# A change to a kernel

A Trainium2 kernel in Tile for eight cores. Each change is traced through the code before it is run; then its result is given, and at the end why.

## The inputs

From the reference program:

~~~python
kernel_name = 'mk_adaln_d1_jaxref_r8_61d2ea'
~~~

The reference program's inputs, by name, type and shape, before any split over the cores:

~~~text
L0_attn_x: bfloat16 [4, 512, 128]
L0_attn_Wd_q_w: bfloat16 [128, 64]
L0_attn_Wd_q_b: bfloat16 [64]
L0_attn_Wu_q_w: bfloat16 [64, 128]
L0_attn_Wu_q_b: bfloat16 [128]
L0_attn_Wq_r_w: bfloat16 [64, 128]
L0_attn_Wq_r_b: bfloat16 [128]
L0_attn_Wk_r_w: bfloat16 [128, 128]
L0_attn_Wk_r_b: bfloat16 [128]
L0_attn_Wd_kv_w: bfloat16 [128, 64]
L0_attn_Wd_kv_b: bfloat16 [64]
L0_attn_Wu_k_w: bfloat16 [64, 128]
L0_attn_Wu_k_b: bfloat16 [128]
L0_attn_Wu_v_w: bfloat16 [64, 128]
L0_attn_Wu_v_b: bfloat16 [128]
L0_attn_Wo_w: bfloat16 [128, 128]
L0_attn_Wo_b: bfloat16 [128]
L0_ffn_Wg: bfloat16 [128, 8]
L0_ffn_W1: bfloat16 [8, 128, 512]
L0_ffn_b1: bfloat16 [8, 512]
L0_ffn_W2: bfloat16 [8, 512, 128]
L0_ffn_b2: bfloat16 [8, 128]
L0_c: bfloat16 [4, 128]
L0_wmod: bfloat16 [128, 768]
~~~

## The kernel

This version passes the check below.

~~~python
from contextlib import ExitStack
import numpy as np
import concourse.bass as bass
from concourse import mybir
from concourse.libnrt import PhysicalAddress, get_dma_mask_from_physical, logical_to_physical_core_id
F32, BF, F16, I32 = mybir.dt.float32, mybir.dt.bfloat16, mybir.dt.float16, mybir.dt.int32
ALU = mybir.AluOpType
ACT = mybir.ActivationFunctionType
AX = mybir.AxisListType
GROUP = [list(range(8))]
D, S, NQ, H, HD, E, FF = 128, 512, 256, 16, 8, 8, 512
TOPK = 512
NT = 64
SLACK = 0.125
SAFE = 80.0
FOLDED = (1, 3, 5, 7)
WARM1, WARM2 = 10, 0
def input_shard_spec():
    return {"L0_attn_x": (("core_a", "core_b"), None, None), "L0_c": (("core_a", "core_b"), None)}
def _consts():
    import ml_dtypes
    p = np.arange(128)
    hb = (p[:, None] // 8 == p[None, :] // 8).astype(float)
    oz = np.zeros((128, 4, 32))
    for r in range(4):
        oz[:, r, 8 * r : 8 * r + 8] = 1
    drop = np.eye(128) - (p[:, None] == 127)
    c16 = np.concatenate([hb, oz.reshape(128, 128), drop], 1).astype(np.float16)
    rmask = ((p[:, None] // 8) % 4 == np.arange(4)[None]).astype(np.float32)
    hmask = (p[:, None] // 8 == np.arange(16)[None]).astype(np.float32)
    c32 = np.concatenate([rmask, hmask], 1).astype(np.float32)
    pos = np.arange(S, dtype=np.float32)
    ang = pos * np.float32(1.0 / 64)
    cs, sn = np.cos(ang), np.sin(ang)
    rope = np.stack([cs - 1, cs - 1, -sn, sn])
    rope = rope.astype(np.float32)
    rope = np.ascontiguousarray(rope.reshape(4, 2, 128, 2).transpose(0, 1, 3, 2)).reshape(4, S)
    sel = np.zeros((4, 32))
    sel[0, 0] = sel[1, 1] = sel[2, 0] = sel[3, 1] = 1
    iota = np.repeat(np.arange(1, NT + 1)[:, None], 8, 1).reshape(1, -1)
    iota = np.broadcast_to(iota, (128, NT * 8)).astype(ml_dtypes.bfloat16)
    return c16, c32, rope, sel.astype(np.float16), iota
def kernel(tc, ins, outs):
    nc = tc.nc
    pe, act, dve, pool, sp = nc.tensor, nc.scalar, nc.vector, nc.gpsimd, nc.sync
    A = {k[len("L0_") :]: v for k, v in ins.items()}
    out = outs[0]
    c16_h, c32_h, rope_h, sel_h, iota_h = _consts()
    c16_d = nc.inline_tensor(c16_h, name="k_c16")
    c32_d = nc.inline_tensor(c32_h, name="k_c32")
    rope_d = nc.inline_tensor(rope_h, name="k_rope")
    sel_d = nc.inline_tensor(sel_h, name="k_sel")
    iota_d = nc.inline_tensor(iota_h, name="k_iota")
    row = lambda ap: ap[:].rearrange("(o n) -> o n", o=1)
    with ExitStack() as es:
        sb = es.enter_context(tc.sbuf_pool(name="sb", bufs=1))
        def T(shape, dt, name):
            return sb.tile(shape, dt, name=name)
        region = ExitStack()
        region.enter_context(tc.manual_schedule())
        col = lambda ap: ap[:].rearrange("(n o) -> n o", o=1)
        xt = T([128, 4, 128], BF, "xt")
        sp.dma_start(out=xt[:].rearrange("p (h n) d -> p h n d", h=2), in_=A["attn_x"][0].rearrange("(h p n) d -> p h n d", p=128, n=2))
        act.preload_act_table_set("natural_log_exp_and_others")
        wmod = T([128, 768], BF, "wmod")
        act.dma_start(out=wmod[:], in_=A["wmod"][:, :])
        wq2 = T([64, 2, 128], BF, "wq2")
        act.dma_start(out=wq2[:, 1, :], in_=A["attn_Wu_q_w"][:, :])
        ident = T([128, 128], F16, "ident")
        pool.memset(ident[:], 0.0)
        pool.affine_select(out=ident[:], in_=ident[:], pattern=[[-1, 128]], compare_op=ALU.not_equal, fill=1.0, base=0, channel_multiplier=1)
        ccol = T([128, 1], BF, "ccol")
        bdc = T([128, 1], BF, "bdc")
        bcol = T([128, 4], BF, "bcol")
        with nc.allow_non_contiguous_dma(reason="single columns"):
            pool.dma_start(out=ccol[:], in_=A["c"][:, :].rearrange("o d -> d o"))
            pool.dma_start(out=bdc[0:64, :], in_=col(A["attn_Wd_q_b"]))
            for i, k in enumerate(("Wq_r_b", "Wu_q_b", "Wu_v_b", "Wk_r_b")):
                pool.dma_start(out=bcol[:, i : i + 1], in_=col(A["attn_" + k]))
                if i == 1:
                    pool.dma_start(out=bdc[64:128, :], in_=col(A["attn_Wd_kv_b"]))
        b1x = T([128, 3, FF], BF, "b1x")
        last = T([1, 128], F16, "last")
        ones16 = T([128, 128], F16, "ones16")
        dve.memset(ones16[:], 1.0)
        eps = T([128, 1], F32, "eps")
        dve.memset(eps[:], 1e-5)
        onesb = T([128, 256], BF, "onesb")
        dve.memset(onesb[:], 1.0)
        brw = T([128, 3, 128], BF, "brw")
        dve.memset(brw[:, 0, :], 1.0078125 / TOPK / NT)
        dve.memset(brw[:, 1, :], -1.359375 / 2048 / NT)
        dve.memset(brw[:, 2, :], 1.359375 / 2048)
        dve.memset(b1x[:], 0.0)
        wd = T([128, 128], BF, "wd")
        sp.dma_start(out=wd[:, 0:64], in_=A["attn_Wd_q_w"][:, :])
        sp.dma_start(out=wd[:, 64:128], in_=A["attn_Wd_kv_w"][:, :])
        wkv = T([128, 2, 128], BF, "wkv")
        sp.dma_start(out=wkv[64:128, 0, :], in_=A["attn_Wu_k_w"][:, :])
        wkr = T([128, 128], BF, "wkr")
        sp.dma_start(out=wkr[:], in_=A["attn_Wk_r_w"][:, :])
        sp.dma_start(out=wq2[:, 0, :], in_=A["attn_Wq_r_w"][:, :])
        sp.dma_start(out=wkv[64:128, 1, :], in_=A["attn_Wu_v_w"][:, :])
        c32 = T([128, 20], F32, "c32")
        sp.dma_start(out=c32[:], in_=c32_d[:, :])
        rmask, hmask = c32[:, 0:4], c32[:, 4:20]
        c16 = T([128, 384], F16, "c16")
        sp.dma_start(out=c16[:], in_=c16_d[:, :])
        hb, oz, drop = c16[:, 0:128], c16[:, 128:256], c16[:, 256:384]
        rope = T([4, S], F32, "rope")
        sp.dma_start(out=rope[:], in_=rope_d[:, :])
        sel = T([4, 32], F16, "sel")
        sp.dma_start(out=sel[:], in_=sel_d[:, :])
        wo = T([128, 128], BF, "wo")
        sp.dma_start(out=wo[:], in_=A["attn_Wo_w"][:, :])
        bo = T([1, 128], BF, "bo")
        sp.dma_start(out=bo[:], in_=row(A["attn_Wo_b"]))
        w1 = T([128, E, FF], BF, "w1")
        w2 = T([128, E, 4, 128], BF, "w2")
        b1e = T([1, FF], BF, "b1e")
        sp.dma_start(out=b1e[:], in_=A["ffn_b1"][7:8, :])
        sp.dma_start(out=b1x[127:128], in_=A["ffn_b1"][1:6:2, :].rearrange("(o e) f -> o e f", o=1))
        b1r = T([32, 128], BF, "b1r")
        sp.dma_start(out=b1r[:], in_=A["ffn_b1"][:, :].rearrange("e (c f) -> (e c) f", f=128))
        for i in range(2):
            e = slice(4 * i, 4 * i + 4)
            sp.dma_start(out=w1[:, e, :], in_=A["ffn_W1"][e].rearrange("e d f -> d e f"))
        for i in range(2):
            e = slice(4 * i, 4 * i + 4)
            sp.dma_start(out=w2[:, e], in_=A["ffn_W2"][e].rearrange("e (c p) h -> p e c h", p=128))
        wg = T([128, E], BF, "wg")
        sp.dma_start(out=wg[:], in_=A["ffn_Wg"][:, :])
        b2 = T([E, 128], BF, "b2")
        sp.dma_start(out=b2[:], in_=A["ffn_b2"][:, :])
        iota = T([128, NT, 8], BF, "iota")
        sp.dma_start(out=iota[:].rearrange("p a b -> p (a b)"), in_=iota_d[:, :])
        pid_pool = nc.gpsimd.partition_id()
        off_pool = nc.gpsimd.snap((pid_pool % 2) * NQ)
        nhalf_pool = nc.gpsimd.snap((pid_pool % 2) * 2)
        xof = T([128, 2, 128], F32, "xof")
        hr = T([128, NQ], F16, "hr")
        w1x = T([128, E, FF], F16, "w1x")
        mx1 = T([128, 128], F16, "mx1")
        vz = T([128, 4, H, 32], F16, "vz")
        KT = T([128, S], F16, "KT")
        QM = T([128, 4, NQ], F16, "QM")
        KT0 = T([32, S], F16, "KT0")
        QM0 = T([32, NQ], F16, "QM0")
        modc = T([128, 4], F32, "modc")
        gab = T([128, 2, 128], F16, "gab")
        wog = T([128, 128], F16, "wog")
        bog = T([1, 128], F16, "bog")
        b2g = T([128, 128], F16, "b2g")
        w2g = T([128, E, 4, 128], F16, "w2g")
        b1c = T([128, 32], F32, "b1c")
        flag = T([1, 1], I32, "flag")
        attnT = T([128, NQ], F16, "attnT")
        MM = dict(skip_group_check=True)
        bq = T([128, 1], F32, "bq")
        gr = T([128, 256], F32, "gr")
        bvc = T([128, 1], F16, "bvc")
        zbs = T([128, 1], F16, "zbs")
        sa16 = T([128, 1], F16, "sa16")
        zk = T([128, 4], F16, "zk")
        z4 = T([128, 4], F16, "z4")
        ropeq = T([4, NQ], F32, "ropeq")
        scc = T([128, 128], F16, "scc")
        hT = T([128, S], F16, "hT")
        wkc = T([128, 128], F16, "wkc")
        wqc = T([128, 132], F16, "wqc")
        wvc = T([128, 128], F16, "wvc")
        sq = T([128, S + NQ], BF, "sq")
        og = T([128, 8, 256], BF, "og")
        qf = T([128, NQ], F16, "qf")
        attn = ExitStack()
        pA = attn.enter_context(tc.psum_pool(name="pA", bufs=1))
        nd = pA.tile([128, 512], F32, name="nd")
        aux = pA.tile([128, 512], F32, name="aux")
        num, den = nd[:, 0:NQ], nd[:, NQ : 2 * NQ]
        pools = {}
        ppool = attn.enter_context(tc.sbuf_pool(name="pp", bufs=5))
        SC = lambda g: (pools["p1"] if g % 2 else pA).tile([128, 1536], F32, name="sc")
        units = [(4 * j + r, half) for r in (1, 2, 3, 0) for half in range(2) for j in (1, 2, 3, 0)]
        groups = [units[i : i + 3] for i in range(0, len(units), 3)]
        first = set()
        def scores(g, fill=512):
            us, sc = groups[g], SC(g)
            if fill:
                pe.matmul(sc[:, 0:fill], lhsT=ident[:], rhs=hT[:, 0:fill], start=True, stop=True, **MM)
            for t in range(2):
                for i, (h, half) in enumerate(us):
                    j, r = h // 4, h % 4
                    kt = 2 * half + t
                    kk, qq = (KT[32 * j : 32 * j + 32], QM[32 * j : 32 * j + 32, r, :]) if h else (KT0, QM0[:])
                    pe.matmul(sc[:, 512 * i + 256 * t : 512 * i + 256 * t + 256], lhsT=kk[:, 128 * kt : 128 * kt + 128], rhs=qq, start=True, stop=True, tile_position=(32 * j, 0), **MM)
            return sc
        pts, pss = {}, {}
        def exps(g, sc):
            w = 512 * len(groups[g])
            pt = ppool.tile([128, 1536], BF, name="pt")
            act.activation(pt[:, 0:w], sc[:, 0:w], ACT.Exp, scale=1.0 / 12)
            pts[g] = pt
        def sums(g):
            n = len(groups[g])
            ps = ppool.tile([128, 3, NQ], BF, name="ps")
            pv = pts[g][:, 0 : 512 * n].rearrange("p (i t q) -> p i t q", i=n, t=2)
            dve.tensor_tensor(ps[:, 0:n, :], pv[:, :, 0, :], pv[:, :, 1, :], ALU.add)
            pss[g] = ps
        def values(b, part):
            for k, which in (((0, 0), (1, 0)), ((0, 1),))[part]:
                for u in range(4 * b, 4 * b + 4):
                    (h, half), (g, i) = units[u], divmod(u, 3)
                    j, r = h // 4, h % 4
                    kt = 2 * half + k
                    st_ = j not in first
                    first.add(j)
                    lhsT, rhs, dst = (vz[:, kt, h, :], pts[g][:, 512 * i + 256 * k : 512 * i + 256 * k + 256], num) if which == 0 else (oz[:, 32 * r : 32 * r + 32], pss[g][:, i, :], den)
                    pe.matmul(dst[32 * j : 32 * j + 32, :], lhsT=lhsT, rhs=rhs, start=st_, stop=b == 7, tile_position=(0, 32 * j), **MM)
        with tc.psum_pool(name="p0", bufs=1) as p0:
            pid_pe = nc.tensor.partition_id()
            off_pe = nc.tensor.snap((pid_pe % 2) * NQ)
            B = [p0.tile([128, 512], F32, name=f"B{i}") for i in range(3)]
            wdp, wqp, wkp, wvp = B[0][:, 0:128], B[0][:, 256:388], aux[:, 256:384], B[0][:, 0:128]
            modp, bqp, zbp, bvp = B[1][:, 0:4], B[1][:, 8:9], B[1][:, 9:10], B[0][:, 400:401]
            htp = [nd[:, 0:256], B[2][:, 0:256]]
            ktp, qtp, vp = [B[2][:, 0:256], nd[:, 0:256]], aux[:, 0:256], aux
            pe.matmul(B[0][:, 401:402], lhsT=ident[:], rhs=ident[:, 0:1], start=True, stop=True, **MM)
            dum0 = SC(0)
            def keep(n):
                for _ in range(n):
                    pe.matmul(dum0[:, 0:256], lhsT=ident[:], rhs=onesb[:], start=True, stop=True, **MM)
            keep(10)
            sce = T([128, 1], F32, "sce")
            act.activation(sce[:], ccol[:], ACT.Exp, scale=-1.0)
            st = T([128, 4, 6], F32, "st")
            mv = T([128, 4, 2], F32, "mv")
            scr = T([128, 1], F32, "scr")
            ccf = T([128, 1], F32, "ccf")
            scf = T([128, 1], F32, "scf")
            sc1 = T([128, 1], F16, "sc1")
            agg = lambda n: dve.bn_aggr(mv[:, n, :], st[:, n, :])
            dve.bn_stats(st[:, 0, :], xt[:, 0, :])
            dve.bn_stats(st[:, 1, :], xt[:, 1, :])
            agg(0)
            dve.bn_stats(st[:, 2, :], xt[:, 2, :])
            agg(1)
            dve.bn_stats(st[:, 3, :], xt[:, 3, :])
            agg(2)
            dve.tensor_copy(ccf[:], ccol[:])
            agg(3)
            dve.tensor_scalar(sce[:], sce[:], 1.0, None, ALU.add)
            pe.matmul(wdp, lhsT=wd[:], rhs=ident[:], start=True, stop=True, **MM)
            keep(2)
            wdT = T([128, 128], F16, "wdT")
            lnv = T([128, 4], F32, "lnv")
            act.activation(lnv[:], mv[:, :, 1], ACT.Ln, bias=eps[:], scale=1.0)
            rs = T([128, 4], F32, "rs")
            act.activation(rs[:], lnv[:], ACT.Exp, scale=-0.5)
            act.activation(wdT[:], wdp, ACT.Copy)
            dve.reciprocal(scr[:], sce[:])
            dve.tensor_scalar(scf[:], ccf[:], scr[:], None, ALU.mult)
            dve.tensor_copy(sc1[:], scf[:])
            act.activation(scc[:], ones16[:], ACT.Copy, scale=scf[:])
            xn = T([128, 4, 128], F16, "xn")
            def norm(n):
                dve.tensor_scalar(xn[:, n, :], xt[:, n, :], mv[:, n, 0:1], rs[:, n : n + 1], ALU.subtract, ALU.mult)
                pe.matmul(htp[n // 2][:, 128 * (n % 2) : 128 * (n % 2) + 128], lhsT=xn[:, n, :], rhs=ident[:], start=True, stop=True, **MM)
            for i, j in enumerate((0, 1, 3, 4)):
                pe.matmul(modp[:, i : i + 1], lhsT=wmod[:, 128 * j : 128 * j + 128], rhs=sc1[:], start=True, stop=i % 2 == 0, **MM)
                if i % 2:
                    pe.matmul(modp[:, i : i + 1], lhsT=ident[:], rhs=ones16[:, 0:1], start=False, stop=True, **MM)
            norm(2)
            norm(3)
            keep(2)
            dve.tensor_copy(modc[:], modp)
            pe.matmul(wkp, lhsT=wdT[64:128, :], rhs=wkv[64:128, 0, :], start=True, stop=False, **MM)
            pe.matmul(wkp, lhsT=ident[:], rhs=wkr[:], start=False, stop=True, **MM)
            norm(0)
            norm(1)
            for i in range(2):
                pe.matmul(wqp[:, 0:128], lhsT=wdT[0:64, :], rhs=wq2[:, i, :], start=i == 0, stop=i == 1, **MM)
            for o, c in ((128, slice(0, 2)), (130, slice(1, 2)), (131, slice(0, 1))):
                pe.matmul(wqp[:, o : o + c.stop - c.start], lhsT=wdT[0:64, :], rhs=wq2[:, 0, c], start=True, stop=True, **MM)
            act.activation(hT[:, 256:512], htp[1], ACT.Copy, scale=modc[:, 1:2])
            act.activation(wkc[:], wkp, ACT.Copy)
            act.activation(wqc[:], wqp, ACT.Copy)
            dve.tensor_copy(sa16[:], modc[:, 0:1])
            dve.tensor_scalar(hT[:, 0:256], htp[0], modc[:, 1:2], None, ALU.mult)
            pool.memset(vz[:], 0.0)
            pool.tensor_copy(xof[:], xt[:, bass.ds(nhalf_pool, 2), :])
            for z, w in ((zk, wkr), (z4, ident)):
                pool.tensor_copy(z[:, 0:2], w[:, 0:2])
                pool.tensor_copy(z[:, 2:3], w[:, 1:2])
                pool.tensor_copy(z[:, 3:4], w[:, 0:1])
            pool.tensor_copy(ropeq[:], rope[:, bass.ds(off_pool, NQ)])
            qown = hT[:, bass.ds(off_pe, NQ)]
            for i in range(2):
                pe.matmul(bqp, lhsT=wq2[:, i, :], rhs=bdc[0:64, :], start=i == 0, stop=False, **MM)
            pe.matmul(zbp, lhsT=wq2[:, 0, :], rhs=bdc[0:64, :], start=False, stop=False, **MM)
            for i in range(2):
                pe.matmul(bqp, lhsT=ident[:], rhs=bcol[:, i : i + 1], start=False, stop=False, **MM)
            pe.matmul(zbp, lhsT=ident[:], rhs=bcol[:, 0:1], start=False, stop=True, **MM)
            pe.matmul(ktp[1], lhsT=wkc[:], rhs=hT[:, 256:512], start=True, stop=True, **MM)
            pe.matmul(ktp[0], lhsT=wkc[:], rhs=hT[:, 0:256], start=True, stop=True, **MM)
            pe.matmul(bqp, lhsT=wqc[:, 0:128], rhs=sa16[:], start=False, stop=True, **MM)
            pe.matmul(qtp, lhsT=wqc[:, 0:128], rhs=qown, start=True, stop=True, **MM)
            pe.matmul(wvp, lhsT=wdT[64:128, :], rhs=wkv[64:128, 1, :], start=True, stop=True, **MM)
            keep(4)
            dve.tensor_copy(bq[:], bqp)
            act.activation(KT[:, 0:256], ktp[0], ACT.Copy)
            act.activation(KT[:, 256:512], ktp[1], ACT.Copy)
            dve.tensor_copy(zbs[:], zbp)
            dve.tensor_scalar(QM[:, 1, :], qtp, bq[:], rmask[:, 1:2], ALU.add, ALU.mult)
            act.activation(wvc[:], wvp, ACT.Copy)
            sc0 = scores(0, 0)
            exps(0, sc0)
            pe.matmul(bvp, lhsT=wkv[64:128, 1, :], rhs=bdc[64:128, :], start=True, stop=False, **MM)
            pe.matmul(bvp, lhsT=ident[:], rhs=bcol[:, 2:3], start=False, stop=False, **MM)
            pe.matmul(bvp, lhsT=wvc[:], rhs=sa16[:], start=False, stop=True, **MM)
            dve.tensor_scalar(qf[:], qtp, bq[:], None, ALU.add)
            dve.tensor_copy(bvc[:], bvp)
            for r in (2, 3, 0):
                pool.tensor_scalar(QM[:, r, :], qf[:], rmask[:, r : r + 1], None, ALU.mult)
        with attn, tc.psum_pool(name="p1", bufs=1) as p1:
            pools["p1"] = p1
            scs = [sc0, scores(1)]
            for i, j in enumerate((2, 5)):
                pe.matmul(nd[:, 128 * i : 128 * i + 128], lhsT=scc[:], rhs=wmod[:, 128 * j : 128 * j + 128], start=True, stop=True, **MM)
            dve.tensor_copy(gr[:], nd[:, 0:256])
            for n in range(4):
                pe.matmul(vp[:, 128 * n : 128 * n + 128], lhsT=hT[:, 128 * n : 128 * n + 128], rhs=wvc[:], start=True, stop=True, **MM)
            for n in range(4):
                vzn = vz[:, n].rearrange("p h m -> p (h m)")
                vzv = bass.AP(vzn.tensor, vzn.offset, [list(vzn.ap[0]), [128, 4], [40, 4], [1, 8]])
                dve.tensor_copy(vzv, vp[:, 128 * n : 128 * n + 128].rearrange("p (j r d) -> p j r d", j=4, r=4))
            zt = T([4, S + NQ], F16, "zt")
            zb = T([4, 2], F32, "zb")
            nm = T([128, 2], F32, "nm")
            bad = T([128, 1], BF, "bad")
            bof = T([1, 128], F32, "bof")
            gm = T([128, 256], F32, "gm")
            gs = T([128, 256], F32, "gs")
            def rope_zk():
                for i, (w, z) in enumerate(((wqc[:, 128:132], zbs[:]), (zk[:], bcol[:, 3:4]))):
                    pe.matmul(nd[0:4, i : i + 1], lhsT=z4[:], rhs=z, start=True, stop=False, **MM)
                    pe.matmul(nd[0:4, i : i + 1], lhsT=w, rhs=sa16[:], start=False, stop=True, **MM)
                pe.matmul(aux[0:4, :], lhsT=zk[:], rhs=hT[:], start=True, stop=True, **MM)
                dve.tensor_copy(zb[:], nd[0:4, 0:2])
                dve.scalar_tensor_tensor(zt[:, 0:S], aux[0:4, :], zb[:, 1:2], rope[:], ALU.add, ALU.mult)
            def rope_zq():
                pe.matmul(aux[0:4, 0:NQ], lhsT=wqc[:, 128:132], rhs=qown, start=True, stop=True, **MM)
                dve.scalar_tensor_tensor(zt[:, S:], aux[0:4, 0:NQ], zb[:, 0:1], ropeq[:], ALU.add, ALU.mult)
            def rope_k():
                pe.matmul(aux[0:32, :], lhsT=sel[:], rhs=zt[:, 0:S], start=True, stop=True, **MM)
                dve.tensor_tensor(KT0[:], aux[0:32, :], KT[0:32, :], ALU.add)
            def rope_q():
                pe.matmul(aux[0:32, 0:NQ], lhsT=sel[:], rhs=zt[:, S:], start=True, stop=True, **MM)
                pe.matmul(aux[0:1, 256:384], lhsT=bvc[:], rhs=wo[:], start=True, stop=True, **MM)
                pe.matmul(aux[:, 384:416], lhsT=b1r[:], rhs=ident[0:32, 0:32], start=True, stop=True, **MM)
                dve.tensor_tensor(QM0[:], aux[0:32, 0:NQ], QM[0:32, 0, :], ALU.add)
                dve.tensor_tensor(bof[:], aux[0:1, 256:384], bo[:], ALU.add)
                dve.tensor_copy(b1c[:], aux[:, 384:416])
            def fold_wo():
                pool.tensor_tensor(wog[:], wo[:], gab[:, 0, :], ALU.mult)
                pool.tensor_tensor(bog[:], bof[:], gab[0:1, 0, :], ALU.mult)
            def squares():
                pool.tensor_tensor(sq[:, 0:S], KT[:], KT[:], ALU.mult)
                pool.tensor_tensor(sq[:, S:], qf[:], qf[:], ALU.mult)
            def squares0k():
                pool.tensor_tensor(sq[0:8, 0:S], KT0[0:8, :], KT0[0:8, :], ALU.mult)
            def squares0q():
                pool.tensor_tensor(sq[0:8, S:], QM0[0:8, :], QM0[0:8, :], ALU.mult)
            def norm_k():
                pe.matmul(aux[:], lhsT=hb, rhs=sq[:, 0:S], start=True, stop=True, **MM)
                dve.reduce_max(nm[:, 0:1], aux[:], axis=AX.X)
            def norm_q():
                pe.matmul(aux[:, 0:NQ], lhsT=hb, rhs=sq[:, S:], start=True, stop=True, **MM)
                dve.reduce_max(nm[:, 1:2], aux[:, 0:NQ], axis=AX.X)
                dve.tensor_scalar(bad[:], nm[:, 0:1], nm[:, 1:2], float((12 * SAFE) ** 2), ALU.mult, ALU.is_ge)
            def guard():
                pe.matmul(aux[:, 0:1], lhsT=ones16[:], rhs=bad[:], start=True, stop=True, **MM)
                dve.tensor_copy(flag[:], aux[0:1, 0:1])
            def gates():
                pool.tensor_scalar(gs[:], gr[:], 0.0, 2.0, ALU.is_ge, ALU.mult)
                pool.tensor_scalar(gs[:], gs[:], -1.0, None, ALU.add)
                pool.tensor_tensor(gm[:], gs[:], gr[:], ALU.mult)
                pool.tensor_scalar(gm[:], gm[:], 0.25, None, ALU.max)
                pool.tensor_tensor(gab[:].rearrange("p a b -> p (a b)"), gs[:], gm[:], ALU.mult)
            def zero_og():
                pool.memset(og[:], 0.0)
            def fold_w2(e):
                pool.tensor_tensor(w2g[:, e], w2[:, e], gab[:, 1:2, :].to_broadcast([128, 4, 128]), ALU.mult)
            def fold_b2():
                pool.memset(b2g[:], 0.0)
                pool.tensor_tensor(b2g[0:E, :], b2[:], gab[0:E, 1, :], ALU.mult)
            def mod_w1():
                pool.memset(hr[:], 1.0)
                pool.memset(last[:], 0.0)
                pool.memset(last[:, 127:128], 1.0)
                pool.tensor_scalar(mx1[:, 0:127], drop[:, 0:127], modc[:, 3:4], None, ALU.mult)
                pool.tensor_copy(mx1[:, 127:128], modc[:, 2:3])
            def fold_w1(i, dst=aux[:]):
                pe.matmul(dst, lhsT=mx1[:], rhs=w1[:, FOLDED[i], :], start=True, stop=i < 3, **MM)
                if i < 2:
                    dve.tensor_tensor(w1x[:, FOLDED[i], :], dst, b1x[:, i, :], ALU.add)
            def fold_w1_last():
                for i in (2, 3):
                    fold_w1(i, wx[:, 512 * i - 1024 : 512 * i - 512])
                pe.matmul(wx[:, 512:1024], lhsT=last[:], rhs=b1e[:], start=False, stop=True, **MM)
            w1f = [lambda i=i: fold_w1(i) for i in range(2)]
            w2f = [lambda e=e: fold_w2(e) for e in range(E)]
            extra = [[mod_w1, squares, gates], [rope_zk], [rope_zq], [rope_k, squares0k], [rope_q, squares0q, fold_wo], [w1f[0], w2f[0], w2f[1], zero_og], [w1f[1]], [norm_k], [norm_q], [guard, fold_b2, w2f[2], w2f[3], w2f[4]], [w2f[5], w2f[6], w2f[7]]]
            after = {2: 0, 3: 1, 4: 2, 6: 3, 7: 4, 8: 5, 10: 6}
            pend = []
            fill = [512, 320, 320, 192, 0, 128, 128, 128, 320]
            for g, us in enumerate(groups):
                if g:
                    exps(g, scs[g])
                    sums(g - 1)
                while pend:
                    values(pend.pop(), 1)
                if g in after:
                    values(after[g], 0)
                    pend.append(after[g])
                for f in extra[g]:
                    f()
                if g + 2 < len(groups):
                    scs.append(scores(g + 2, fill[g]))
            wx = SC(1)
            fold_w1_last()
            fl = nc.values_load(flag[0:1, 0:1], min_val=0, max_val=256)
            values(6, 1)
            sums(10)
            act.activation(w1x[:, FOLDED[3], :], wx[:, 512:1024], ACT.Copy)
            values(7, 0)
            values(7, 1)
            dve.tensor_tensor(w1x[:, FOLDED[2], :], wx[:, 0:512], b1x[:, 2, :], ALU.add)
            with tc.If(fl > 0):
                with tc.sbuf_pool(name="sp3", bufs=1) as s3:
                    ps = SC(1)
                    sps, sc3, num3, den3 = ps[:, 0:512], ps[:, 512:768], ps[:, 1024:1280], ps[:, 1280:1536]
                    dve.tensor_copy(KT[0:8, :], KT0[0:8, :])
                    dve.tensor_copy(QM[0:32, 0, :], QM0[:])
                    qall = s3.tile([128, NQ], F16, name="qall")
                    dve.tensor_tensor(qall[:], QM[:, 0, :], QM[:, 1, :], ALU.add)
                    dve.tensor_tensor(qall[:], qall[:], QM[:, 2, :], ALU.add)
                    dve.tensor_tensor(qall[:], qall[:], QM[:, 3, :], ALU.add)
                    vt = s3.tile([128, 4, 128], F16, name="vt")
                    for n in range(4):
                        vzn = vz[:, n].rearrange("p h m -> p (h m)")
                        vzv = bass.AP(vzn.tensor, vzn.offset, [list(vzn.ap[0]), [128, 4], [40, 4], [1, 8]])
                        dve.tensor_copy(vt[:, n, :].rearrange("p (j r d) -> p j r d", j=4, r=4), vzv)
                    hcol = s3.tile([128, 1], F32, name="hcol")
                    mx = s3.tile([128, 2], F32, name="mx")
                    mh = s3.tile([128, 2, 128], BF, name="mh")
                    qh = s3.tile([128, NQ], F16, name="qh")
                    pt3 = s3.tile([128, NQ], BF, name="pt3")
                    rd3 = s3.tile([128, NQ], F32, name="rd3")
                    acc3 = s3.tile([128, NQ], F32, name="acc3")
                    dve.memset(acc3[:], 0.0)
                    with tc.For_i(0, H, 1) as h:
                        dve.tensor_copy(hcol[:], hmask[:, bass.ds(h, 1)])
                        dve.tensor_scalar(qh[:], qall[:], hcol[:], None, ALU.mult)
                        for qt in range(2):
                            pe.matmul(sps, lhsT=qh[:, 128 * qt : 128 * qt + 128], rhs=KT[:], start=True, stop=True, **MM)
                            dve.reduce_max(mx[:, qt : qt + 1], sps, axis=AX.X)
                            dve.tensor_scalar(mh[:, qt, :], ident[:], mx[:, qt : qt + 1], -1.0, ALU.mult, ALU.mult)
                        for kt in range(4):
                            for qt in range(2):
                                q = slice(128 * qt, 128 * qt + 128)
                                pe.matmul(sc3[:, q], lhsT=KT[:, 128 * kt : 128 * kt + 128], rhs=qh[:, q], start=True, stop=False, **MM)
                                pe.matmul(sc3[:, q], lhsT=ones16[:], rhs=mh[:, qt, :], start=False, stop=True, **MM)
                            act.activation(pt3[:], sc3, ACT.Exp, scale=1.0 / 12)
                            pe.matmul(num3, lhsT=vt[:, kt, :], rhs=pt3[:], start=kt == 0, stop=kt == 3, **MM)
                            pe.matmul(den3, lhsT=ones16[:], rhs=pt3[:], start=False, stop=kt == 3, **MM)
                        dve.reciprocal(rd3[:], den3)
                        dve.scalar_tensor_tensor(rd3[:], num3, hcol[:], rd3[:], ALU.mult, ALU.mult)
                        dve.tensor_tensor(acc3[:], acc3[:], rd3[:], ALU.add)
                    dve.tensor_copy(num, acc3[:])
                    dve.memset(den, 1.0)
            dum = SC(0)
            def warm(n, dst=dum):
                for _ in range(n):
                    pe.matmul(dst[:, 0:256], lhsT=ident[:], rhs=hT[:, 0:256], start=True, stop=True, **MM)
            x1p = aux[:, 0:NQ]
            for n in range(2):
                pe.matmul(x1p[:, 128 * n : 128 * n + 128], lhsT=onesb[0:1, 0:128], rhs=bog[:], start=n == 0, stop=False, **MM)
            warm(5)
            dens = T([128, NQ], F32, "dens")
            for n in range(2):
                q = slice(128 * n, 128 * n + 128)
                act.activation(dens[:, q], den[:, q], ACT.Ln)
            for n in range(2):
                q = slice(128 * n, 128 * n + 128)
                act.activation(dens[:, q], dens[:, q], ACT.Exp, scale=-1.0)
                dve.tensor_tensor(attnT[:, q], num[:, q], dens[:, q], ALU.mult)
            for n in range(2):
                q = slice(128 * n, 128 * n + 128)
                pe.matmul(x1p[:, q], lhsT=attnT[:, q], rhs=wog[:], start=False, stop=True, **MM)
            x1 = T([128, 2, 128], F32, "x1")
            dve.tensor_tensor(x1[:].rearrange("p n d -> p (n d)"), x1p, xof[:].rearrange("p n d -> p (n d)"), ALU.add)
            warm(WARM1)
        with tc.psum_pool(name="p4", bufs=1) as p4:
            HP = lambda shape, dt=F32: p4.tile(shape, dt, name="hp", bufs=3)
            MS = lambda shape: p4.tile(shape, F32, name="ms", bufs=1)
            ypb = [p4.tile([128, 512], F32, name=f"yp{i}") for i in range(4)]
            yp = lambda e, n: ypb[(0, 0, 1, 1, 3, 2, 0, 1)[e]][:, 256 * (e in (1, 3)) + 128 * n : 256 * (e in (1, 3)) + 128 * n + 128]
            st2 = T([128, 2, 6], F32, "st2")
            mv2 = T([128, 2, 2], F32, "mv2")
            for n in range(2):
                dve.bn_stats(st2[:, n, :], x1[:, n, :])
            for n in range(2):
                dve.bn_aggr(mv2[:, n, :], st2[:, n, :])
            ln2 = T([128, 2], F32, "ln2")
            act.activation(ln2[:], mv2[:, :, 1], ACT.Ln, bias=eps[:], scale=1.0)
            rs2 = T([128, 2], F32, "rs2")
            act.activation(rs2[:], ln2[:], ACT.Exp, scale=-0.5)
            act.preload_act_table_set("gelu_and_others")
            xn2 = T([128, 2, 128], F16, "xn2")
            h2 = T([128, NQ], F16, "h2")
            wm = MS([128, 256])
            warm(WARM2, wm)
            h2p = [HP([128, 128]) for _ in range(2)]
            lgp = HP([128, 2, E])
            for n in range(2):
                dve.tensor_scalar(xn2[:, n, :], x1[:, n, :], mv2[:, n, 0:1], rs2[:, n : n + 1], ALU.subtract, ALU.mult)
                pe.matmul(h2p[n][:], lhsT=xn2[:, n, :], rhs=ident[:], start=True, stop=True, **MM)
            warm(2, wm)
            for n in range(2):
                q = slice(128 * n, 128 * n + 128)
                dve.tensor_scalar(h2[:, q], h2p[n][:], modc[:, 3:4], modc[:, 2:3], ALU.mult, ALU.add)
                act.activation(hr[0:127, q], h2p[n][0:127, :], ACT.Copy)
                pe.matmul(lgp[:, n, :], lhsT=h2[:, q], rhs=wg[:], start=True, stop=True, **MM)
            lg = T([128, E, 2], F32, "lg")
            dve.tensor_copy(lg[:], lgp[:].rearrange("p n e -> p e n"))
            lx = T([128, 8, 2], F32, "lx")
            with tc.collective(replica_groups=GROUP, shared_outs=[lx[:]], sems=1) as cc:
                (recv,) = cc.sems
                cc.remote_dma_broadcast_einops(lx[:], lg[:], remote_sem=recv, rearrange="R p S n -> S p R n")
                cc.wait_inc(recv, 16, acquire=[lx[:]])
            gt = T([128, E, 2], F32, "gt")
            mk = T([128, 8, 2], F32, "mk")
            msk = T([128, 8, 2], F32, "msk")
            rr = [T([128, 16], F32, f"rr{i}") for i in range(3)]
            db = [T([128, 16], BF, f"db{i}") for i in range(3)]
            nn = [T([128, 1], F32, f"nn{i}") for i in range(3)]
            lxf = lx[:].rearrange("p r n -> p (r n)")
            def bracket():
                pn = T([128, 2], BF, "pn")
                scrap = T([128, 16], F32, "scrap")
                dve.tensor_scalar(scrap[:], lxf, 1e-20, 0.0, ALU.max, ALU.add, accum_out=pn[:, 0:1])
                dve.tensor_scalar(scrap[:], lxf, 0.0, 0.0, ALU.min, ALU.add, accum_out=pn[:, 1:2])
                br = MS([128, 2])
                pe.matmul(br[:, 0:1], lhsT=brw[:, 0, :], rhs=pn[:, 0:1], start=True, stop=False, **MM)
                pe.matmul(br[:, 0:1], lhsT=brw[:, 1, :], rhs=pn[:, 1:2], start=False, stop=True, **MM)
                pe.matmul(br[:, 1:2], lhsT=brw[:, 2, :], rhs=pn[:, 1:2], start=True, stop=True, **MM)
                rw = T([128, 1], F32, "rw")
                dve.reciprocal(rw[:], br[:, 0:1])
                lo = T([128, 1], F32, "lo")
                dve.tensor_scalar(db[0][:], lxf, br[:, 1:2], rw[:], ALU.subtract, ALU.mult)
                dve.tensor_copy(lo[:], br[:, 1:2])
                return lambda: dve.tensor_scalar(rr[0][:], lxf, lo[:], rw[:], ALU.subtract, ALU.mult)
            def search(it, *hooks):
                cnt = MS([128, NT])
                for v0 in (0, 8):
                    ind = T([128, NT, 8], BF, f"ind{v0}")
                    dve.tensor_tensor(ind[:], db[it][:, v0 : v0 + 8].unsqueeze(1).to_broadcast([128, NT, 8]), iota[:], ALU.is_ge)
                    for v in range(8):
                        pe.matmul(cnt[:], lhsT=ones16[:], rhs=ind[:, :, v], start=(v0 + v == 0), stop=(v0 + v == 15), **MM)
                for f in hooks:
                    f()
                junk = T([128, NT], F32, "junk")
                off = -SLACK if it < 2 else 0.0
                dve.tensor_scalar(junk[:], cnt[:], float(TOPK) - 0.5, off, ALU.is_ge, ALU.add, accum_out=nn[it][:])
                if it < 2:
                    s = NT / (1.0 + SLACK)
                    dve.tensor_scalar(db[it + 1][:], rr[it][:], nn[it][:], s, ALU.subtract, ALU.mult)
                else:
                    dve.tensor_scalar(msk[:].rearrange("p r n -> p (r n)"), db[2][:], nn[2][:], None, ALU.is_ge)
            def refine(it):
                s = NT / (1.0 + SLACK)
                dve.tensor_scalar(rr[it + 1][:], rr[it][:], nn[it][:], s, ALU.subtract, ALU.mult)
            def gate_act():
                act.activation(gt[:], lg[:], ACT.Tanh, scale=0.5)
            def gate_dve():
                dve.tensor_scalar(gt[:], gt[:], 0.5, 0.5, ALU.mult, ALU.add)
            hids = {}
            def w1mm(k):
                e, c2 = k // 2, k % 2
                if c2 == 0:
                    hids[e] = hpool.tile([128, 4, NQ], BF, name="hid")
                hp = HP([128, 2, NQ])
                fold = e in FOLDED
                for t in range(2):
                    c = 2 * c2 + t
                    pe.matmul(hp[:, t, :], lhsT=(w1x if fold else w1)[:, e, 128 * c : 128 * c + 128], rhs=hr[:] if fold else h2[:], start=True, stop=True, **MM)
                if fold:
                    act.activation(hids[e][:, 2 * c2 : 2 * c2 + 2, :], hp[:], ACT.Gelu)
                else:
                    for t in range(2):
                        c = 2 * c2 + t
                        act.activation(hids[e][:, c, :], hp[:, t, :], ACT.Gelu, bias=b1c[:, 4 * e + c : 4 * e + c + 1])
            def w2mm(e):
                for n in range(2):
                    for c in range(4):
                        pe.matmul(yp(e, n), lhsT=hids[e][:, c, 128 * n : 128 * n + 128], rhs=w2g[:, e, c, :], start=(n == 0 and c == 0 and e not in (1, 3)), stop=c == 3, **MM)
            acc = T([128, 2, 128], F32, "acc")
            ob = T([128, 2, 128], BF, "ob")
            wt = T([128, E, 2], F32, "wt")
            wt16 = T([128, 2, 128], F16, "wt16")
            pool.memset(wt16[:], 0.0)
            wtT = T([128, NQ], F16, "wtT")
            def exchange():
                with tc.collective(replica_groups=GROUP, shared_outs=[mk[:]], sems=1) as cc:
                    (recv,) = cc.sems
                    cc.remote_dma_broadcast_einops(mk[:], msk[:], remote_sem=recv, rearrange="R p S n -> S p R n")
                    cc.wait_inc(recv, 16, acquire=[mk[:]])
            def selected():
                early(1)
                dve.tensor_tensor(wt[:], mk[:], gt[:], ALU.mult)
                pool.tensor_copy(wt16[:, :, 0:E], wt[:].rearrange("p e n -> p n e"))
            def combine(e):
                for n in range(2):
                    dve.scalar_tensor_tensor(acc[:, n, :], yp(e, n), wt[:, e, n : n + 1], x1[:, n, :] if e == 5 else acc[:, n, :], ALU.mult, ALU.add)
            ye = [T([128, 512], F16, f"ye{i}") for i in range(3)]
            dg = [T([128, 128], F16, f"dg{i}") for i in range(10)]
            def early(i):
                if i == 0:
                    act.activation(ye[i][:], ypb[i][:], ACT.Copy)
                elif i == 1:
                    dve.tensor_copy(ye[i][:], ypb[i][:])
                else:
                    dve.tensor_copy(ye[2][:, 0:256], ypb[3][:, 0:256])
            def weights():
                for i in range(10):
                    e, n = i // 2, i % 2
                    (dve if i < 7 else pool).tensor_scalar(dg[i][:], ident[:], wt[:, e, n : n + 1], None, ALU.mult)
                early(2)
            fb = {}
            def bias2a():
                fb["a"] = bp = MS([128, 512])
                for n in range(2):
                    pe.matmul(bp[:, 256 + 128 * n : 384 + 128 * n], lhsT=wt16[:, n, :], rhs=ident[:], start=n == 0, stop=True, **MM)
                act.activation(wtT[:], bp[:, 256:512], ACT.Copy)
            def bias2b():
                bp = MS([128, 512])
                for n in range(2):
                    o = bp[:, 128 * n : 128 * n + 128]
                    for e in range(5):
                        pe.matmul(o, lhsT=dg[2 * e + n][:], rhs=ye[e // 2][:, 256 * (e % 2) + 128 * n : 256 * (e % 2) + 128 * n + 128], start=n == 0 and e == 0, stop=False, **MM)
                    pe.matmul(o, lhsT=wtT[:, 128 * n : 128 * n + 128], rhs=b2g[:], start=False, stop=True, **MM)
                for n in range(2):
                    dve.tensor_tensor(ob[:, n, :], acc[:, n, :], bp[:, 128 * n : 128 * n + 128], ALU.add)
            hpool = es.enter_context(tc.sbuf_pool(name="hp", bufs=3))
            fin = {}
            pre = {6: [gate_act], 8: [lambda: early(0)], 12: [selected, weights]}
            mid = {
                3: [lambda: fin.update(rr0=bracket())],
                5: [lambda: search(0, lambda: fin["rr0"]())],
                7: [lambda: search(1, lambda: refine(0))],
                9: [lambda: search(2, lambda: refine(1), gate_dve)],
                11: [exchange],
                15: [bias2a],
            }
            w1mm(0)
            w1mm(1)
            w1mm(2)
            for k in range(3, 16):
                for f in pre.get(k, []):
                    f()
                w1mm(k)
                for f in mid.get(k, []):
                    f()
                if k % 2 == 1:
                    w2mm((k - 3) // 2)
            combine(5)
            combine(6)
            w2mm(7)
            combine(7)
            bias2b()
            dst = out[:, :, :].rearrange("b s d -> (b s) d").rearrange("(r p n) d -> p r (n d)", p=128, n=2)
            sp.dma_start(out=dst[:, 0, :], in_=ob[:].rearrange("p n d -> p (n d)"))
            hv = [slice(0, 64), slice(64, 128)]
            with tc.collective(replica_groups=GROUP, shared_outs=[og[:]], sems=2) as cc:
                for arm in tc.SwitchCoreId([mybir.EngineType.Pool], n=128):
                    rank, me = arm.logical % 8, arm.pa.phys
                    phys = [logical_to_physical_core_id(arm.logical - rank + r, arm.node_id_4) for r in range(8)]
                    if rank:
                        root = PhysicalAddress.from_phys(phys[0], node_id=arm.node_id_4)
                        for recv, h in zip(cc.sems, hv):
                            cc.remote_dma(og[h, rank, :], ob[h].rearrange("p n d -> p (n d)"), remote_sem=recv, pid=root.pnc, routing_id=root.rid, dma_engine_mask=get_dma_mask_from_physical(me, phys[0]))
                    else:
                        cc.wait_entry_barrier(synchronizes=[og[:]])
                        for recv, h in zip(cc.sems, hv):
                            cc.wait_inc(recv, sum(bin(get_dma_mask_from_physical(p, me)).count("1") for p in phys[1:]), acquire=[og[h]])
            for h in hv:
                sp.dma_start(out=dst[h, 1:8, :], in_=og[h, 1:8, :])
        region.close()
~~~

## The check

Each version is built for the chip and then run in the instruction-level simulator with its race detector on. The run must end, and the outputs must be finite and agree with the reference within bounds. A version can fail by a data race, a semaphore race, a deadlock, NaN or inf, wrong values, a read of memory that it has not written, or a refusal by the build. The simulator fills memory that was never written with NaN and refuses most reads of bytes that still belong to an earlier tile. Tile gives a tile its slot at its first write; tiles of one tag take their slots in the order in which the code first writes them, while other ready work may be reordered; a deadlock over slots is found when the kernel is built.

## Change 1, to the kernel above

~~~diff
--- before.py
+++ after.py
@@ -14,7 +14,7 @@
 SLACK = 0.125
 SAFE = 80.0
 FOLDED = (1, 3, 5, 7)
-WARM1, WARM2 = 10, 0
+WARM1, WARM2 = 13, 0
 def input_shard_spec():
     return {"L0_attn_x": (("core_a", "core_b"), None, None), "L0_c": (("core_a", "core_b"), None)}
 def _consts():
@@ -79,7 +79,7 @@
                 pool.dma_start(out=bcol[:, i : i + 1], in_=col(A["attn_" + k]))
                 if i == 1:
                     pool.dma_start(out=bdc[64:128, :], in_=col(A["attn_Wd_kv_b"]))
-        b1x = T([128, 3, FF], BF, "b1x")
+        b1x = T([128, 4, FF], BF, "b1x")
         last = T([1, 128], F16, "last")
         ones16 = T([128, 128], F16, "ones16")
         dve.memset(ones16[:], 1.0)
@@ -119,7 +119,8 @@
         w2 = T([128, E, 4, 128], BF, "w2")
         b1e = T([1, FF], BF, "b1e")
         sp.dma_start(out=b1e[:], in_=A["ffn_b1"][7:8, :])
-        sp.dma_start(out=b1x[127:128], in_=A["ffn_b1"][1:6:2, :].rearrange("(o e) f -> o e f", o=1))
+        sp.dma_start(out=b1x[127:128, 0:3], in_=A["ffn_b1"][1:6:2, :].rearrange("(o e) f -> o e f", o=1))
+        sp.dma_start(out=b1x[127:128, 3], in_=A["ffn_b1"][0:1, :])
         b1r = T([32, 128], BF, "b1r")
         sp.dma_start(out=b1r[:], in_=A["ffn_b1"][:, :].rearrange("e (c f) -> (e c) f", f=128))
         for i in range(2):
@@ -434,10 +435,9 @@
             act.activation(w1x[:, FOLDED[3], :], wx[:, 512:1024], ACT.Copy)
             values(7, 0)
             values(7, 1)
-            dve.tensor_tensor(w1x[:, FOLDED[2], :], wx[:, 0:512], b1x[:, 2, :], ALU.add)
             with tc.If(fl > 0):
                 with tc.sbuf_pool(name="sp3", bufs=1) as s3:
-                    ps = SC(1)
+                    ps = SC(0)
                     sps, sc3, num3, den3 = ps[:, 0:512], ps[:, 512:768], ps[:, 1024:1280], ps[:, 1280:1536]
                     dve.tensor_copy(KT[0:8, :], KT0[0:8, :])
                     dve.tensor_copy(QM[0:32, 0, :], QM0[:])
@@ -482,6 +482,7 @@
             def warm(n, dst=dum):
                 for _ in range(n):
                     pe.matmul(dst[:, 0:256], lhsT=ident[:], rhs=hT[:, 0:256], start=True, stop=True, **MM)
+            dve.tensor_tensor(w1x[:, FOLDED[2], :], wx[:, 0:512], b1x[:, 2, :], ALU.add)
             x1p = aux[:, 0:NQ]
             for n in range(2):
                 pe.matmul(x1p[:, 128 * n : 128 * n + 128], lhsT=onesb[0:1, 0:128], rhs=bog[:], start=n == 0, stop=False, **MM)
@@ -590,11 +591,13 @@
                 if c2 == 0:
                     hids[e] = hpool.tile([128, 4, NQ], BF, name="hid")
                 hp = HP([128, 2, NQ])
-                fold = e in FOLDED
+                fold, bm = e in FOLDED, e == 0
                 for t in range(2):
                     c = 2 * c2 + t
-                    pe.matmul(hp[:, t, :], lhsT=(w1x if fold else w1)[:, e, 128 * c : 128 * c + 128], rhs=hr[:] if fold else h2[:], start=True, stop=True, **MM)
-                if fold:
+                    if bm:
+                        pe.matmul(hp[:, t, :], lhsT=b1x[:, 3, 128 * c : 128 * c + 128], rhs=onesb[:], start=True, stop=False, **MM)
+                    pe.matmul(hp[:, t, :], lhsT=(w1x if fold else w1)[:, e, 128 * c : 128 * c + 128], rhs=hr[:] if fold else h2[:], start=not bm, stop=True, **MM)
+                if fold or bm:
                     act.activation(hids[e][:, 2 * c2 : 2 * c2 + 2, :], hp[:], ACT.Gelu)
                 else:
                     for t in range(2):
~~~

### Trace

1. The diff in order.
 - WARM1 goes from 10 to 13: three more PE writes of `dum[:, 0:256]`, tag "sc" of pool `pA`.
 - `b1x` grows from [128, 3, 512] to [128, 4, 512] BF in SBUF.
 - The one DMA into `b1x[127:128]` becomes two: slices 0:3 and slice 3, the latter from row 0 of `ffn_b1`.
 - The DVE add that reads `wx[:, 0:512]` leaves its place before `tc.If` and reappears after it, behind `def warm`.
 - Inside the If, `ps = SC(1)` (pool `p1`) becomes `SC(0)` (pool `pA`).
 - `w1mm` for e == 0 gets a bias matmul from `b1x[:, 3, ...]` and `onesb`, `start=not bm` on the main matmul, and one Gelu over all of `hp` without bias.

2. WARM1. `warm(WARM1)` writes columns 0:256 of `dum` with `start=True`, from `ident` and `hT`, both long written. Nothing reads `dum`. The extra matmuls are ordinary accesses of the tile before its pool closes, so `p4` takes the space only after them. Only time changes.

3. Size of `b1x`. 4*512*2 = 4096 bytes per partition against 3072, a growth of 1 KiB. The large tiles are four of 8 KiB (`w1`, `w2`, `w1x`, `w2g`), `pp` with 5*(3072+1536) = 23040 bytes, and many of 4 KiB or less. The total stands far below the roughly 208 KiB that the Trainium skill's SBUF page leaves usable.

4. Who writes slice 3 of `b1x`? `dve.memset(b1x[:], 0.0)` covers the full tile, now four slices, on all 128 partitions. The DMAs come later in program order and overwrite partition 127, so the tracked write-after-write orders them. Shapes: `b1x[127:128, 0:3]` is [1, 3, 512], and `[1:6:2, :]` picks rows 1, 3, 5, rearranged to [1, 3, 512]. `b1x[127:128, 3]` is [1, 512], and `A["ffn_b1"][0:1, :]` is [1, 512]. Both are BF to BF on SP, so no cast is needed. A start partition of 127 is a DMA destination, as the former line used. The later readers `b1x[:, i, :]` with i = 0, 1 and `b1x[:, 2, :]` see the same rows 1, 3, 5. Slice 3 is complete before its matmul by a tracked dependency.

5. Pool slots around the If. There are 32 units in groups of three, so groups 0 to 10. Even groups use `pA`, odd ones `p1`. Banks: `nd` 1, `aux` 1, `sc` of `pA` 3, `sc` of `p1` 3, eight in all, unchanged. Before the If, the last tile of `pA`'s "sc" is scores(10), whose reader is `exps(10, ...)`. The last of `p1`'s is `wx`, following scores(9).

6. Does `ps` now collide with `wx`? `wx` stays in `p1`'s three banks across the If because the DVE read follows. `ps` sits in `pA`'s three banks, where scores(10) is finished once the Exp of group 10 has read it. That Exp is issued in the loop's last trip, ahead of the If. Leaving `ps` at `SC(1)` would have had it wait for a read behind the If, a cycle; the changed line takes the other pool, so no such wait exists.

7. Then `dum = SC(0)` follows `ps` in the same slot. Order of first writes: `ps` by the `sps` matmul inside the If, then `dum` by `warm(5)` after it. All accesses of `ps` lie inside the If, the last being DVE reads of `den3` and `num3` in the loop, so its release depends on nothing behind `dum`. Could the untaken branch leave `dum` waiting? The formerly printed `ps` was likewise first written in the If in an outer pool, with later `p4` tiles taking its banks, and Tile generates the waits around the If as one unit. No line gives `dum` a dependency on something later.

8. Contents of `ps` on the taken path: `sps` bank 0, `sc3` bank 1, `num3` and `den3` bank 2. `num3` with `start=True` at kt = 0 clears that bank's bits, then `den3` with `start=False` overwrites its clear columns. `SC(0)` has the same 1536-column shape, so the arithmetic is unchanged.

9. The moved add. It writes `w1x[:, 5, :]` from `wx[:, 0:512]` and `b1x[:, 2, :]`, still inside `with attn, ... p1`, so `wx` is live. ACT reads `wx[:, 512:1024]`, another bank. Nothing in the If writes `wx`. The first reader of `w1x[:, 5]` is `w1mm(10)`, far later. The bias of slice 7 went through PE, untouched.

10. The new group in `w1mm`, k = 0: c = 0, 1. `hp` is [128, 2, 256] F32, exactly 2 KiB, one bank. t = 0: the bias matmul with `start=True` clears the bank's bits, overwrites columns 0:256 and sets their bits. The main matmul with `start=False` accumulates and ends the group. t = 1: `start=True` clears all bits again. Does this hurt t = 0? The PSUM page says bits are cleared, not data, and no later matmul touches columns 0:256. Columns 256:512 then get bias plus product. k = 1 does c = 2, 3 in a fresh `hp`; k = 2 has e = 1 and `bm` False, giving `start=True` as formerly.

11. Value of the bias: lhsT [128, 128] is zero but for partition 127, rhs `onesb` [128, 256] is 1.0, so out[f, q] = b1[0, 128c+f]. That equals column 4*0+c of `b1c`, made by transposing `b1r`. Both operands are BF; the main pair is `w1` BF with `h2` F16, as e = 2 also uses. Gelu over [128, 2, 256] writes `hids[0][:, 2*c2:2*c2+2, :]`, of the same shape, with no second bias added. For e = 2, 4, 6 the per-column bias remains.

12. No fault was found on any schedule. The riskiest new access is `wx` read behind an If that takes another "sc" tile; `ps = SC(0)` closes it, placing that tile in `pA`. The bias accumulation in one bank is closed by its complete t = 0 group before t = 1's clear. The forecast is a pass.

Verdict before the run: it passes the check (chance of passing: 91 in 100).

### Result

The version passed the check.

## Why change 1 passed

A near version deadlocked:

~~~text
concourse.bass_interp.DeadlockException: Deadlock detected!
Tile sc_660 (needed by I-656, BassTileConditionalBlock from kernel.py::438) is waiting for a slot of tag 'sc' (without tag= or offset=, a tile's tag is its name) of pool 'p1' (bufs=1); all of that tag's slots are held by sc_619.
If the tiles on a line above must be live at the same time, raise bufs= for their tag or give some of them another tag.
Core 0, ins I-735, InstTensorTensor from kernel.py::485 deadlocked waiting for instruction I-656, BassTileConditionalBlock from kernel.py::438 to start in instruction I-735
[cut]
~~~

From that version to this one:

~~~diff
--- before.py
+++ after.py
@@ -438,5 +438,5 @@
             with tc.If(fl > 0):
                 with tc.sbuf_pool(name="sp3", bufs=1) as s3:
-                    ps = SC(1)
+                    ps = SC(0)
                     sps, sc3, num3, den3 = ps[:, 0:512], ps[:, 512:768], ps[:, 1024:1280], ps[:, 1280:1536]
                     dve.tensor_copy(KT[0:8, :], KT0[0:8, :])
~~~

The place most easily broken is the slot of tag `sc` in pool `p1`. `wx = SC(1)` takes that pool's only slot, and this change moves its reader, `dve.tensor_tensor(w1x[:, FOLDED[2], :], wx[:, 0:512], b1x[:, 2, :], ALU.add)`, behind `tc.If(fl > 0)`. The slot is therefore held until after the block. The block is scheduled as one unit, so a tile first written inside it needs its slot before the block can start.

With `ps = SC(1)` the block waits for `wx`'s slot while the add that would free it stands behind the block. The message says this: `sc_660`, needed by the conditional block I-656, waits for tag 'sc' of pool 'p1' (bufs=1), held by `sc_619`, and I-735, an `InstTensorTensor`, waits for I-656. The message names neither variable, but the code fixes both. By the line numbers of the diffs, line 438 is `with tc.If(fl > 0):` and line 485 is the moved add, so I-735 is that add. `wx` is the last tile of that tag and pool first written before the block, so `sc_619` is `wx`.

`ps = SC(0)` takes `pA`'s slot instead. Its previous tile is `scores(10)`, whose reader `exps(10, ...)` is issued in the loop before the If; `dum = SC(0)` first writes after it. In the original kernel `SC(1)` was safe because the add stood before the If.

The rule comes from the message, from the scheduling of an If as a unit, and from this kernel's `tc.manual_schedule()`, which keeps the add behind the If.

On a chip. No chip run of this version is shown, and a pass in the simulator leaves that open.

The trace in hindsight. Step 6 decided it: it named the cycle that `SC(1)` would have made, which the near version's run then showed. Step 7 closes the following tile, `dum`. Its closing fact is that all of `ps`'s accesses lie inside the If, so its release waits for nothing behind `dum`.

Recounted: 32 units give 11 groups, 0 to 10; 1 + 1 + 3 + 3 banks make 8; `b1x` goes from 3072 to 4096 bytes per partition; `pp` holds 23040 bytes. The pass settles the build's slot order. It does not show the branch taken, so the arithmetic of step 8 there is not run as far as the printed lines show.

To carry over. When a tile's last read is moved behind a Tile If and `manual_schedule` keeps it there, as in this kernel, check whether any tile first written inside that If shares its tag and pool with bufs=1; if so, the block and the read wait on each other.
